# A change to a kernel

A Trainium2 kernel in raw Bass. Each change is traced through the code before it is run; then its result is given, and at the end why.

## The inputs

From the reference program:

~~~python
kernel_name = 'mk_gnn_resnorm_d4_gnn_r64_d4fde3'
~~~

The reference program's inputs, by name, type and shape:

~~~text
x: float32 [50000, 128]
src: int32 [12500]
dst: int32 [12500]
edge_attr_128: float32 [12500, 128]
edge_weight: float32 [12500]
L0_gnn_W: float32 [128, 384]
L0_gnn_b: float32 [128]
L1_gnn_W: float32 [128, 128]
L1_gnn_att_src: float32 [8, 16]
L1_gnn_att_dst: float32 [8, 16]
L1_gnn_bias: float32 [128]
L1_gnn_bn_gamma: float32 [128]
L1_gnn_bn_beta: float32 [128]
L2_gnn_W_neigh: float32 [128, 128]
L2_gnn_b_neigh: float32 [128]
L2_gnn_W_edge: float32 [128, 256]
L2_gnn_b_edge: float32 [128]
L2_gnn_W_lin: float32 [128, 256]
L2_gnn_b_lin: float32 [128]
L3_gnn_W1: float32 [128, 128]
L3_gnn_b1: float32 [128]
L3_gnn_W2: float32 [128, 128]
L3_gnn_b2: float32 [128]
L3_gnn_W3: float32 [128, 128]
L3_gnn_b3: float32 [128]
~~~

## The kernel

This version passes the check below. Parts that the changes do not touch are left out, as marked.

~~~python
from contextlib import ExitStack, contextmanager
import concourse.bass as bass
from concourse import mybir
F32 = mybir.dt.float32
BF16 = mybir.dt.bfloat16
I32 = mybir.dt.int32
ALU = mybir.AluOpType
ACT = mybir.ActivationFunctionType
AX = mybir.AxisListType
D = 128
NT = 4
ROWS = 128 * NT
GT = 4
GE = 128 * GT
# ... lines 15 to 19 left out
LOADS = 8
PER_STEP = 4
# ... lines 22 to 41 left out
def stage(nc):
    used = []
    def semaphore(name):
# ... lines 45 to 51 left out
def rounds(engine, full, slots, body, tail=None):
    whole = full // slots
# ... lines 54 to 61 left out
def staggered(engine, full, tail, slots, parts, warm=None):
# ... lines 63 to 66 left out
    def step(k, r=0):
        for lag, body, size, tail_size in parts:
            g = k - lag
            if 0 <= g < groups:
                whole = g < full
# ... lines 72 to 80 left out
def reused(g, slots=2):
    return not isinstance(g, int) or g >= slots
def edge_groups(engine, sh, *parts, slots=2):
    staggered(engine, sh["eg"], sh["tail_e"] > 0, slots, [(lag, body, GT, sh["tail_e"]) for lag, body in parts])
def edge_rings(engine, sh, *parts):
    edge_groups(engine, sh, *parts, slots=4)
def both_groups(engine, sh, edge_parts, node_parts):
# ... lines 88 to 90 left out
    turn = 4 if edge_parts else LOADS // PER_STEP
# ... lines 92 to 102 left out
    steps, first, whole = 0, 0, []
# ... lines 104 to 119 left out
def run_stages(nc, sh, edge_stage=None, node_stage=None):
# ... lines 121 to 150 left out
def edge_rows(table, g, tiles, first=0, columns=slice(None)):
# ... lines 152 to 154 left out
    def sb(name, shape, dt):
        c[name] = ctx.enter_context(nc.sbuf_tensor(name, shape, dt))
        return c[name]
# ... lines 158 to 162 left out
    sb("ident", [128, 128], F32)
    sb("identb", [128, 128], BF16)
    sb("before", [128, 128], F32)
# ... lines 166 to 190 left out
            dve.tensor_scalar(c["ident"][:, :], row, col, None, ALU.is_equal)
            dve.tensor_scalar(c["identb"][:, :], row, col, None, ALU.is_equal)
            dve.tensor_scalar(c["before"][:, :], row, col, None, ALU.is_lt)
            dve.tensor_scalar(c["above"][:, :], row, col, None, ALU.is_gt)
    return c
def sort_positions(nc, c, sh, keys):
    with stage(nc) as (ctx, semaphore):
        hi, et = sh["hi"], sh["et"]
        sorts = []
        for q, (tag, cols, row, pos, count_table) in enumerate(keys):
            def sb(name, shape, dt=F32):
                return ctx.enter_context(nc.sbuf_tensor(f"{tag}_{name}", shape, dt))
            def ps(name):
                return ctx.enter_context(nc.psum_tensor(f"{tag}_{name}", [128, 512], F32))
# ... lines 205 to 226 left out
        turned = ctx.enter_context(nc.psum_tensor("sort_turned", [128, 512], F32))
# ... lines 228 to 232 left out
        with nc.Block() as block:
            @block.sync
            def _(sp):
                for b in sorts:
                    sp.dma_start(b["key_i"][:, :], b["cols"]).then_inc(b["keys_in"], 16)
# ... lines 238 to 292 left out
            def _(act):
                for b in sorts:
                    act.wait_ge(b["counted"], et)
                    act.wait_ge(b["zeroed"], 1)
                    act.activation(b["count"][:, 0:hi], b["hist"][:, 0:hi], ACT.Copy).then_inc(b["count_out"], 1)
# ... lines 298 to 306 left out
                def take(t, s, r):
                    for b in sorts:
# ... lines 309 to 311 left out
                        act.activation(b["at_tile"][:, s, :], b["hist"][:, 0:hi], ACT.Copy).then_inc(b["table_out"], 1)
# ... lines 313 to 401 left out
def flat(tile):
    return tile.rearrange("p a b -> p (a b)")
def load_weights(nc, ctx, semaphore, c, sh, t):
    w = {}
    def sb(name, shape, dt=F32):
        w[name] = ctx.enter_context(nc.sbuf_tensor("w_" + name, shape, dt))
        return w[name]
    def sem(name):
        return semaphore("w_" + name)
# ... lines 411 to 448 left out
            def link(instruction):
                instruction.then_inc(linked, 1)
                done[0] += 1
                dve.wait_ge(linked, done[0])
# ... lines 453 to 475 left out
def norm_buffers(nc, ctx, semaphore, tag, eps, slots=2):
    def sb(name, shape):
        return ctx.enter_context(nc.sbuf_tensor(f"{tag}_{name}", shape, F32))
    nm = {"eps": eps, "stats": sb("stats", [128, slots, NT, 6]), "moments": sb("moments", [128, slots, NT, 2]),
          "dev": sb("dev", [128, slots, NT]), "inv": sb("inv", [128, slots, NT])}
    for name in ("stats_made", "moments_made", "dev_made", "inv_made", "carried"):
        nm[name] = semaphore(f"{tag}_{name}")
# ... lines 483 to 496 left out
def norm_deviation(nm, act, g, s, p, t):
    act.wait_ge(nm["moments_made"], g + 1)
    act.activation(nm["dev"][0:p, s, 0:t], nm["moments"][0:p, s, 0:t, 1], ACT.Sqrt,
                   bias=nm["eps"][0:p, :]).then_inc(nm["dev_made"], 1)
# ... lines 501 to 509 left out
def edge_rows_stage(nc, ctx, semaphore, c, sh, t, w, pos, pos_s):
    def sb(name, shape, dt=F32):
        return ctx.enter_context(nc.sbuf_tensor("p_" + name, shape, dt))
    def ps(name):
        return ctx.enter_context(nc.psum_tensor("p_" + name, [128, 512], F32))
    def sem(name):
        return semaphore("p_" + name)
# ... lines 517 to 525 left out
    cut = sb("cut", [128, sh["et"]])
# ... lines 527 to 537 left out
    hidden = sb("hidden", [128, 2, GE])
# ... lines 539 to 629 left out
    def tensor(pe):
# ... lines 631 to 637 left out
        def turn(g, k, r, tiles):
# ... lines 639 to 646 left out
        def project(g, k, r, tiles):
# ... lines 648 to 669 left out
    def scalar(act):
# ... lines 671 to 682 left out
        def decay1(g, k, r, tiles):
# ... lines 684 to 687 left out
            act.activation(soft1[:, s, 0:n], act1[:, 0:n], ACT.Abs, bias=w["l3b1"][:, :]).then_inc(abs1, 1)
            act.wait_ge(abs1, g + 1)
            act.activation(soft1[:, s, 0:n], soft1[:, s, 0:n], ACT.Exp, scale=-1.0).then_inc(exp1, 1)
        def decay2(g, k, r, tiles):
# ... lines 692 to 695 left out
            act.activation(soft2[:, s, 0:n], act2[:, 0:n], ACT.Abs).then_inc(abs2, 1)
# ... lines 697 to 708 left out
        def copies(g, k, r, tiles):
# ... lines 710 to 714 left out
            act.activation(ea_t[:, s, 0:n], turned_e[:, 0:n], ACT.Copy).then_inc(x_t_out, 1)
        def messages(g, k, r, tiles):
# ... lines 717 to 719 left out
            act.activation(row[:, k, 0:tiles, 0:128], message[:, 0:tiles * 128].rearrange("p (t f) -> p t f", f=128),
                           ACT.Copy).then_inc(message_out, 1)
# ... lines 722 to 725 left out
        def link(instruction):
            instruction.then_inc(linked, 1)
            done[0] += 1
            dve.wait_ge(linked, done[0])
# ... lines 730 to 779 left out
def dense_stage(nc, ctx, semaphore, c, sh, tag, src, dst, weight, bias_m, eps, gram=None):
    def sb(name, shape, dt=F32):
        return ctx.enter_context(nc.sbuf_tensor(f"{tag}_{name}", shape, dt))
    def ps(name):
        return ctx.enter_context(nc.psum_tensor(f"{tag}_{name}", [128, 512], F32))
    def sem(name):
        return semaphore(f"{tag}_{name}")
# ... lines 787 to 792 left out
    norm = norm_buffers(nc, ctx, semaphore, tag + "_norm", eps, 4)
    x_in = [sem(f"x_in{k}") for k in range(LOADS)]
    y_stored = [sem(f"y_stored{s}") for s in range(LOADS)]
    x_turned, x_t_out, sum_made, u_made, y_made = (
        sem(k) for k in ("x_turned", "x_t_out", "sum_made", "u_made", "y_made"))
# ... lines 798 to 811 left out
    def sync(sp):
# ... lines 813 to 819 left out
        def load(g, k, r, size):
            p, t = size
            if reused(g, LOADS):
                sp.wait_ge(u_made, g - LOADS + 1)
# ... lines 824 to 832 left out
    def tensor(pe):
# ... lines 834 to 836 left out
        def turn(g, k, r, size):
# ... lines 838 to 845 left out
        def project(g, k, r, size):
# ... lines 847 to 849 left out
            if reused(g, banks):
                pe.wait_ge(u_made, g + 1 - banks)
# ... lines 852 to 865 left out
    def scalar(act):
        def copy(g, k, r, size):
# ... lines 868 to 871 left out
            act.activation(view(x_t[:, k % 2, :], p, t), view(turned[k % banks], p, t), ACT.Copy).then_inc(x_t_out, 1)
        def deviation(g, k, r, size):
            norm_deviation(norm, act, g, k % 4, *size)
        def finish():
            if gram:
                act.wait_ge(gram_added, groups)
                act.activation(gram[1][:, :], gram_ps[:, 0:129], ACT.Copy).then_inc(x_t_out, 1)
        return [(0, copy), (3, deviation)], finish
    def vector(dve):
# ... lines 881 to 889 left out
        def add(g, k, r, size):
            p, t = size
            dve.wait_ge(sum_made, g + 1)
            dve.scalar_tensor_tensor(flat(u[0:p, k % 4, 0:t, :]), summed[k % banks][0:p, 0:t * 128], 0.0,
                                     flat(x[0:p, k, 0:t, :]), ALU.max, ALU.add).then_inc(u_made, 1)
        def stats(g, k, r, size):
            p, t = size
            dve.wait_ge(u_made, g + 1)
# ... lines 898 to 900 left out
        def invert(g, k, r, size):
            norm_invert(norm, dve, g, k % 4, *size)
        def scale(g, k, r, size):
# ... lines 904 to 909 left out
            norm_scale(norm, dve, y[0:p, s, 0:t, :], u[0:p, s, 0:t, :], g, s, p, t).then_inc(y_made, 1)
# ... lines 911 to 925 left out
def last_dense_stage(nc, ctx, semaphore, c, sh, w, src, table):
    def sb(name, shape, dt=F32):
        return ctx.enter_context(nc.sbuf_tensor("d2_" + name, shape, dt))
    def ps(name):
        return ctx.enter_context(nc.psum_tensor("d2_" + name, [128, 512], F32))
    def sem(name):
        return semaphore("d2_" + name)
# ... lines 933 to 962 left out
    def tensor(pe):
        pe.matmul(row_ps[:, :], c["onesb"][:, :], flat(w["lone_mc"][:, :, :]), start=True, stop=True) \
            .then_inc(row_made, 1)
        def turn(g, k, r, size):
# ... lines 967 to 973 left out
        def project(g, k, r, size):
# ... lines 975 to 986 left out
    def scalar(act):
        def copy(g, k, r, size):
# ... lines 989 to 992 left out
            act.activation(view(x_t[:, k % 2, :], p, t), view(turned[k % 2], p, t), ACT.Copy).then_inc(x_t_out, 1)
# ... lines 994 to 1024 left out
    def vector(dve):
        dve.wait_ge(row_made, 1)
        def invert(g, k, r, size):
# ... lines 1028 to 1066 left out
    o = {"joined": ctx.enter_context(nc.sbuf_tensor(tag + "_joined", [128, sh["ep"] + 1], BF16))}
# ... lines 1068 to 1070 left out
def order_stage(nc, inner, semaphore, c, sh, tag, o, table, first_column):
    def sb(name, shape, dt=F32):
        return inner.enter_context(nc.sbuf_tensor(f"{tag}o_{name}", shape, dt))
    def sem(name):
        return semaphore(f"{tag}o_{name}")
# ... lines 1076 to 1080 left out
    rows_in, linked, columns_made, spread, copied = (
        sem(k) for k in ("rows_in", "linked", "columns_made", "spread", "copied"))
# ... lines 1083 to 1090 left out
            def link(instruction):
                instruction.then_inc(linked, 1)
                done[0] += 1
                dve.wait_ge(linked, done[0])
# ... lines 1095 to 1104 left out
    def tensor(pe):
        def finish():
            pe.wait_ge(columns_made, 1)
            def spread_out(g, s, r, tiles):
# ... lines 1109 to 1114 left out
                last.then_inc(spread, 1)
            edge_groups(pe, sh, (0, spread_out))
        return [], finish
    def scalar(act):
        def finish():
            def copy(g, s, r, tiles):
                act.wait_ge(spread, g + 1)
                act.activation(o["joined"][:, bass.ds(g * GE, tiles * 128)], bank[:, 0:tiles * 128],
                               ACT.Copy).then_inc(copied, 1)
# ... lines 1124 to 1126 left out
def layer0_ends(nc, c, sh, t, w, o):
    with stage(nc) as (ctx, semaphore):
        def sb(name, shape, dt=F32):
            return ctx.enter_context(nc.sbuf_tensor("e0_" + name, shape, dt))
        def sem(name):
            return semaphore("e0_" + name)
# ... lines 1133 to 1141 left out
        norm = norm_buffers(nc, ctx, semaphore, "e0_norm", c["ln_eps"])
# ... lines 1143 to 1145 left out
        message_turned, x_turned, total_made, x_t_out, sum_made, u_made, y_made, at_made, issuing = (
            sem(k) for k in ("message_turned", "x_turned", "total_made", "x_t_out", "sum_made", "u_made", "y_made",
                             "at_made", "issuing"))
        with nc.Block() as block:
            @block.sync
            def _(sp):
                def load(g, k, r, tiles):
                    if reused(g, 4):
                        sp.wait_ge(u_made, g - 3)
# ... lines 1155 to 1181 left out
            def _(pe):
                def turn(g, k, r, tiles):
# ... lines 1184 to 1187 left out
                    for j in range(tiles):
                        last = pe.transpose(message_t[s][:, j * 128:(j + 1) * 128], rows[:, k, j, 0:128], c["ident"][:, :])
# ... lines 1190 to 1192 left out
                    for j in range(tiles):
                        last = pe.transpose(turned[s][:, j * 128:(j + 1) * 128], rows[:, k, j, 128:256], c["ident"][:, :])
                    last.then_inc(x_turned, 1)
                def project(g, k, r, tiles):
# ... lines 1197 to 1199 left out
                    if reused(g):
                        pe.wait_ge(u_made, g - 1)
                    pe.matmul(summed[s][:, 0:tiles * 128], c["onesb"][:, :], flat(w["b0_m"][:, 0:tiles, :]), start=True,
                              stop=False, skip_group_check=True)
                    for j in range(tiles):
                        cols = slice(j * 128, (j + 1) * 128)
                        pe.matmul(summed[s][:, cols], x_t[:, s, cols], w["w0x"][:, :], start=False, stop=True,
                                  skip_group_check=True)
                        last = pe.matmul(summed[s][:, cols], total[:, s, cols], c["ident"][:, :], start=False, stop=True,
                                         skip_group_check=True)
                    last.then_inc(sum_made, 1)
                edge_rings(pe, sh, (0, turn), (1, project))
            @block.scalar
            def _(act):
                def copy(g, k, r, tiles):
# ... lines 1215 to 1219 left out
                    act.activation(x_t[:, s, 0:n], turned[s][:, 0:n], ACT.Copy).then_inc(x_t_out, 1)
                edge_rings(act, sh, (0, copy), (2, lambda g, k, r, tiles: norm_deviation(norm, act, g, k % 2, 128, tiles)))
            @block.vector
            def _(dve):
                def sum_up(g, k, r, tiles):
# ... lines 1225 to 1231 left out
                    dve.tensor_tensor_scan(
                        total[:, s, 0:n], o["joined"][:, bass.ds(g * GE, n)], message_t[s][:, 0:n],
                        total[:, 1 - s, GE - 1:GE] if reused(g, 1) else 0.0, ALU.mult, ALU.add).then_inc(total_made, 1)
                def measure(g, k, r, tiles):
# ... lines 1236 to 1239 left out
                    dve.scalar_tensor_tensor(
                        u[:, s, 0:tiles, :], summed[s][:, 0:tiles * 128].rearrange("p (t f) -> p t f", f=128), 0.0,
                        rows[:, k, 0:tiles, 128:256], ALU.max, ALU.add).then_inc(u_made, 1)
                    dve.wait_ge(u_made, g + 1)
                    norm_measure(norm, dve, u[:, s, 0:tiles, :], g, s, 128, tiles)
                def scale(g, k, r, tiles):
# ... lines 1246 to 1249 left out
                    norm_invert(norm, dve, g, s, 128, tiles)
                    norm_scale(norm, dve, y[:, k, 0:tiles, :], u[:, s, 0:tiles, :], g, s, 128, tiles).then_inc(y_made, 1)
                edge_rings(dve, sh, (0, sum_up), (2, scale), (1, measure))
def slot_groups(sh, s, slots=2):
    return len(range(s, sh["eg"] + (1 if sh["tail_e"] else 0), slots))
def slot_tiles(sh, s, slots=2):
    return sum(sh["tail_e"] if g == sh["eg"] else GT for g in range(s, sh["eg"] + (1 if sh["tail_e"] else 0), slots))
def attention(nc, c, sh, t, w, o, mixed_all, sums):
    with stage(nc) as (ctx, semaphore):
        def sb(name, shape=None, dt=F32):
            return ctx.enter_context(nc.sbuf_tensor("at_" + name, shape or [128, 2, GE], dt))
        def sem(name):
            return semaphore("at_" + name)
        groups = sh["eg"] + (1 if sh["tail_e"] else 0)
        own_at, other_at = (sb(k, [128, 4, GT], I32) for k in ("own_at", "other_at"))
        xa, xb = sb("xa", [128, 4, GT, 128]), sb("xb", [128, 4, GT, 128])
        xa_t, xb_t = sb("xa_t"), sb("xb_t")
# ... lines 1267 to 1275 left out
        whole = inverse = scaled
        old = both = result = weighted
        sum_parts, square_parts = sb("sum_parts", [128, groups]), sb("square_parts", [128, groups])
        turned_a, turned_b, score, own_score, value0, value1, own_value0, own_value1 = (
            ctx.enter_context(nc.psum_tensor("at_" + k, [128, 512], F32))
            for k in ("turned_a", "turned_b", "score", "own_score", "value0", "value1", "own_value0", "own_value1"))
# ... lines 1282 to 1288 left out
        with nc.Block() as block:
            @block.gpsimd
            def _(pool):
                last_node = pool.to_reg(sh["n"] - 1)
                def gather(g, k, r, tiles):
# ... lines 1294 to 1301 left out
                    for j in range(tiles):
                        for to, numbers in ((xa, own_at), (xb, other_at)):
# ... lines 1304 to 1307 left out
                edge_rings(pool, sh, (0, gather))
            @block.tensor
            def _(pe):
                def turn(g, k, r, tiles):
# ... lines 1312 to 1314 left out
                    for j in range(tiles):
                        pe.transpose(turned_a[:, j * 128:(j + 1) * 128], xa[:, k, j, :], c["ident"][:, :])
                        last_ = pe.transpose(turned_b[:, j * 128:(j + 1) * 128], xb[:, k, j, :], c["ident"][:, :])
                    last_.then_inc(S["x_turned"], 1)
                def project(g, k, r, tiles):
# ... lines 1320 to 1323 left out
                    pe.matmul(score[:, 0:n], w["ws"][:, :], xb_t[:, s, 0:n], start=True, stop=False)
                    pe.matmul(score[:, 0:n], w["wd"][:, :], xa_t[:, s, 0:n], start=False, stop=True) \
# ... lines 1326 to 1328 left out
                    pe.matmul(own_score[:, 0:n], w["wsd"][:, :], xa_t[:, s, 0:n], start=True, stop=True) \
# ... lines 1330 to 1332 left out
                    pe.matmul(value[s][:, 0:n], w["w1"][:, :], xb_t[:, s, 0:n], start=True, stop=True)
                    pe.matmul(own_value[s][:, 0:n], w["w1"][:, :], xa_t[:, s, 0:n], start=True, stop=True) \
                        .then_inc(S["value_made"], 1)
                edge_rings(pe, sh, (0, turn), (1, project))
            @block.scalar
            def _(act):
                def copies(g, k, r, tiles):
# ... lines 1340 to 1343 left out
                    act.activation(xa_t[:, s, 0:n], turned_a[:, 0:n], ACT.Copy)
                    act.activation(xb_t[:, s, 0:n], turned_b[:, 0:n], ACT.Copy).then_inc(S["x_t_out"], 1)
                def masks(g, k, r, tiles):
# ... lines 1347 to 1351 left out
                    act.activation(restart[:, s, 0:n], o["joined"][:, bass.ds(g * GE, n)], ACT.Copy, scale=-NEG, bias=NEG) \
                        .then_inc(S["restart_made"], 1)
                    act.activation(last[:, k, 0:n], o["joined"][:, bass.ds(g * GE + 1, n)], ACT.Copy, scale=-1.0, bias=1.0) \
                        .then_inc(S["last_made"], 1)
                def leaks(g, k, r, tiles):
# ... lines 1357 to 1362 left out
                    act.activation(logit[:, s, 0:n], score[:, 0:n], ACT.Copy, scale=SLOPE)
                    act.activation(own[:, s, 0:n], own_score[:, 0:n], ACT.Copy, scale=SLOPE).then_inc(S["leaks_made"], 1)
# ... lines 1365 to 1379 left out
                def logs(g, k, r, tiles):
                    s, n = k % 2, tiles * 128
                    act.wait_ge(S["whole_made"], g + 1)
                    act.activation(whole[:, s, 0:n], whole[:, s, 0:n], ACT.Ln).then_inc(S["log_made"], 1)
                def invert(g, k, r, tiles):
                    s, n = k % 2, tiles * 128
                    act.wait_ge(S["log_made"], g + 1)
                    act.activation(inverse[:, s, 0:n], whole[:, s, 0:n], ACT.Exp, scale=-1.0).then_inc(S["inverse_made"], 1)
# ... lines 1388 to 1393 left out
                edge_rings(act, sh, (0, copies), (1, leaks), (3, logs), (3, invert), (2, exps), (0, masks), (5, square))
            @block.vector
            def _(dve):
# ... lines 1397 to 1430 left out
                def mix(g, k, r, tiles):
# ... lines 1432 to 1458 left out
                    dve.scalar_tensor_tensor(whole[:, s, 0:n], scaled[:, s, 0:n], SOFTMAX_EPS, keep_own[:, s, 0:n],
# ... lines 1460 to 1474 left out
                edge_rings(dve, sh, (0, weigh), (2, divide), (1, mix))
# ... lines 1476 to 1479 left out
def batch_norm(nc, c, sh, w, gram, sums, out):
    with stage(nc) as (ctx, semaphore):
        def sb(name, shape):
            return ctx.enter_context(nc.sbuf_tensor("bn_" + name, shape, F32))
        def sem(name):
            return semaphore("bn_" + name)
# ... lines 1486 to 1490 left out
        linked, product, product_out, reduced, reduced_out, var_made, dev_made, columns, spread = (
            sem(k) for k in ("linked", "product", "product_out", "reduced", "reduced_out", "var_made", "dev_made", "columns", "spread"))
        with nc.Block() as block:
            @block.tensor
            def _(pe):
# ... lines 1496 to 1500 left out
                pe.matmul(a[:, 128:256], scale_all[:, :], c["ident"][:, :], start=True, stop=True)
                pe.matmul(a[:, 256:384], shift_all[:, :], c["ident"][:, :], start=True, stop=True).then_inc(spread, 1)
            @block.scalar
            def _(act):
                act.wait_ge(var_made, 1)
                act.activation(dev[:, :], var[:, :], ACT.Sqrt, bias=bn_eps[:, :]).then_inc(dev_made, 1)
            @block.vector
            def _(dve):
                done = [0]
                def link(instruction):
                    instruction.then_inc(linked, 1)
                    done[0] += 1
                    dve.wait_ge(linked, done[0])
# ... lines 1514 to 1535 left out
                dve.wait_ge(spread, 1)
# ... lines 1537 to 1539 left out
def layer1_ends(nc, c, sh, t, o, mixed, bn):
    with stage(nc) as (ctx, semaphore):
        def sb(name, shape, dt=F32):
            return ctx.enter_context(nc.sbuf_tensor("e1_" + name, shape, dt))
        def sem(name):
            return semaphore("e1_" + name)
# ... lines 1546 to 1549 left out
        turned = [ctx.enter_context(nc.psum_tensor(f"e1_turned{k}", [128, 512], F32)) for k in range(2)]
        norm = norm_buffers(nc, ctx, semaphore, "e1_norm", c["ln_eps4"])
        rows_in = [sem("rows_in0"), sem("rows_in1")]
        scattered = [sem("scattered0"), sem("scattered1")]
        active_made, turn_made, u_made, y_made, at_made, issuing = (
            sem(k) for k in ("active_made", "turn_made", "u_made", "y_made", "at_made", "issuing"))
        with nc.Block() as block:
            @block.sync
            def _(sp):
                def load(g, s, r, tiles):
                    if reused(g):
                        sp.wait_ge(u_made, g - 1)
# ... lines 1562 to 1564 left out
            def _(act):
                def activate(g, s, r, tiles):
# ... lines 1567 to 1569 left out
                    act.activation(active[:, s, 0:n], mixed[:, bass.ds(g * GE, n)], ACT.Relu,
                                   bias=bn["shift"][:, :], scale=bn["scale"][:, :]).then_inc(active_made, 1)
                edge_groups(act, sh, (0, activate), (1, lambda g, s, r, tiles: norm_deviation(norm, act, g, s, 128, tiles)))
            @block.tensor
            def _(pe):
                def turn(g, s, r, tiles):
                    pe.wait_ge(active_made, g + 1)
                    if reused(g):
                        pe.wait_ge(u_made, g - 1)
                    for j in range(tiles):
                        last = pe.transpose(turned[s][:, j * 128:(j + 1) * 128], active[:, s, j * 128:(j + 1) * 128],
                                            c["ident"][:, :])
                    last.then_inc(turn_made, 1)
                edge_groups(pe, sh, (0, turn))
            @block.vector
            def _(dve):
                def measure(g, s, r, tiles):
# ... lines 1587 to 1590 left out
                    dve.tensor_tensor(flat(u[:, s, 0:tiles, :]), turned[s][:, 0:tiles * 128],
                                      flat(rows[:, s, 0:tiles, :]), ALU.add).then_inc(u_made, 1)
                    dve.wait_ge(u_made, g + 1)
                    norm_measure(norm, dve, u[:, s, 0:tiles, :], g, s, 128, tiles)
                def scale(g, s, r, tiles):
# ... lines 1596 to 1598 left out
                    norm_invert(norm, dve, g, s, 128, tiles)
                    norm_scale(norm, dve, y[:, s, 0:tiles, :], u[:, s, 0:tiles, :], g, s, 128, tiles).then_inc(y_made, 1)
# ... lines 1601 to 1612 left out
                out=table, out_offset=bass.IndirectOffsetOnAxis(ap=at[:, s, j:j + 1], axis=0),
                in_=y[:, s, j, :], in_offset=None, bounds_check=last_node, oob_is_err=False) \
                .then_inc(scattered[s], 16)
    edge_groups(pool, sh, (0, scatter))
    for s in range(2):
        pool.wait_ge(scattered[s], 16 * slot_tiles(sh, s))
# ... lines 1619 to 1632 stand in the diff
    linked, spread_made, product, z_made, log_made, chained = (
        sem(k) for k in ("linked", "spread_made", "product", "z_made", "log_made", "chained"))
    def tensor(pe):
        pe.matmul(products[:, 0:128], w["w2n"][:, :], w["w2l_b"][:, :], start=True, stop=True)
        pe.matmul(products[:, 128:256], c["ones"][:, :], w["l3w3"][:, :], start=True, stop=True)
        pe.wait_ge(spread_made, 1)
        pe.matmul(products[:, 256:384], spread[:, :], w["w2l_b"][:, :], start=True, stop=True) \
            .then_inc(product, 1)
        return [], None
    def scalar(act):
        act.wait_ge(z_made, 1)
        act.activation(size[:, :], z[:, :], ACT.Abs).then_inc(chained, 1)
        act.wait_ge(chained, 1)
        act.activation(decayed[:, :], size[:, :], ACT.Exp, scale=-1.0).then_inc(chained, 1)
        act.wait_ge(chained, 2)
        act.activation(logged[:, :], decayed[:, :], ACT.Ln, scale=0.5, bias=half[:, :]).then_inc(log_made, 1)
        return [], None
    def vector(dve):
        done = [0]
        def link(instruction):
            instruction.then_inc(linked, 1)
            done[0] += 1
            dve.wait_ge(linked, done[0])
        dve.memset(half[:, :], 0.5)
# ... lines 1657 to 1664 stand in the diff
            link(dve.tensor_scalar(total[:, :], total[:, :], 1.0 / D, None, ALU.mult))
            link(dve.tensor_scalar(out[:, :], rows[:, :], total[:, 0:1], None, ALU.subtract))
        centre(w["wz"], whole)
        centre(centred, bz)
        bias_parts(dve, link, w, centred, w["bz_mc"])
        dve.wait_ge(log_made, 1)
        link(dve.scalar_tensor_tensor(lone[:, :], z[:, :], 0.0, logged[:, :], ALU.max, ALU.add))
        bias_parts(dve, link, w, lone, w["lone_m"])
        centre(centred, lone)
        bias_parts(dve, link, w, centred, w["lone_mc"])
        return [], None
    return {"tensor": tensor, "scalar": scalar, "vector": vector}
def layer2_ends(nc, c, sh, t, w, o):
    with stage(nc) as (ctx, semaphore):
        def sb(name, shape, dt=F32):
            return ctx.enter_context(nc.sbuf_tensor("e2_" + name, shape, dt))
        def sem(name):
# ... lines 1682 to 1689 stand in the diff
        u, u2, rows = sb("u", [128, 2, GT, 128]), sb("u2", [128, 2, GT, 128]), sb("rows", [128, 4, GT, 2 * D])
        y, y2 = rows[:, :, :, 0:D], rows[:, :, :, D:2 * D]
        turned_a, turned_b, h_ps, gap_ps, own_ps, new_ps, out_ps, lone_ps = (
            ctx.enter_context(nc.psum_tensor("e2_" + k, [128, 512], F32))
            for k in ("turned_a", "turned_b", "h_ps", "gap_ps", "own_ps", "new_ps", "out_ps", "lone_ps"))
        norm, norm2 = norm_buffers(nc, ctx, semaphore, "e2_norm", c["ln_eps"]), norm_buffers(nc, ctx, semaphore, "e2_norm2", c["ln_eps"])
        gathered = [sem(f"gathered{k}") for k in range(4)]
        scattered = [sem(f"scattered{k}") for k in range(4)]
        (at_made, x_turned, x_t_out, h_made, h_out, new_made, new_out, seg_made, count_made, num_made, inv_made,
         mean_made, out_made, u_made, y_made, u2_made, y2_made, lone_made, put_made, issuing) = (sem(k) for k in (
             "at_made", "x_turned", "x_t_out", "h_made", "h_out", "new_made", "new_out", "seg_made", "count_made",
             "num_made", "inv_made", "mean_made", "out_made", "u_made", "y_made", "u2_made", "y2_made", "lone_made",
             "put_made", "issuing"))
        log_made = sem("log_made")
        with nc.Block() as block:
            @block.gpsimd
            def _(pool):
                last_node = pool.to_reg(sh["n"] - 1)
                def gather(g, k, r, tiles):
                    if reused(g, 4):
                        pool.wait_ge(gathered[k], r * 32 * GT)
                    row_numbers(pool, own_at, k, tiles, o["own_at"], g, at_made)
                    row_numbers(pool, other_at, k, tiles, o["other_at"], g, at_made)
# ... lines 1713 to 1719 stand in the diff
                            pool.indirect_dma_start(
                                out=to[:, k, j, :], out_offset=None, in_=t["x2"],
                                in_offset=bass.IndirectOffsetOnAxis(ap=numbers[:, k, j:j + 1], axis=0),
                                bounds_check=last_node, oob_is_err=False).then_inc(gathered[k], 16)
                def scatter(g, k, r, tiles):
# ... lines 1725 to 1736 left out
                edge_rings(pool, sh, (0, gather), (6, scatter))
# ... lines 1738 to 1740 left out
            def _(pe):
                pe.matmul(lone_ps[:, :], c["onesb"][:, :], flat(w["lone_m"][:, :, :]), start=True, stop=True) \
                    .then_inc(lone_made, 1)
                def turn(g, k, r, tiles):
# ... lines 1745 to 1748 left out
                    for j in range(tiles):
                        pe.transpose(turned_a[:, j * 128:(j + 1) * 128], xa[:, k, j, :], c["ident"][:, :])
                        last = pe.transpose(turned_b[:, j * 128:(j + 1) * 128], xb[:, k, j, :], c["ident"][:, :])
                    last.then_inc(x_turned, 1)
                def project(g, k, r, tiles):
                    s = k % 2
                    n = tiles * 128
                    pe.wait_ge(x_t_out, g + 1)
                    if reused(g, 1):
# ... lines 1758 to 1766 stand in the diff
                    n = tiles * 128
# ... lines 1768 to 1775 stand in the diff
                    pe.wait_ge(mean_made, g + 1)
                    if reused(g, 1):
                        pe.wait_ge(u_made, g)
                    pe.matmul(out_ps[:, 0:tiles * 128], c["onesb"][:, :], flat(w["b2l_m"][:, 0:tiles, :]), start=True,
# ... lines 1780 to 1800 stand in the diff
                    act.wait_ge(count_made, g + 1)
                    if reused(g, 1):
                        act.wait_ge(inv_made, g)
                    act.activation(log_count[:, 0:n], count[:, s, 0:n], ACT.Ln).then_inc(log_made, 1)
                def invert(g, k, r, tiles):
                    n = tiles * 128
                    act.wait_ge(log_made, g + 1)
# ... lines 1808 to 1827 stand in the diff
                def aggregate(g, k, r, tiles):
                    s = k % 2
                    n = tiles * 128
                    joined = o["joined"][:, bass.ds(g * GE, n)]
                    if reused(g, 1):
                        dve.wait_ge(count_made, g)
                        dve.wait_ge(mean_made, g)
                    if reused(g):
                        dve.wait_ge(log_made, g - 1)
                    dve.tensor_tensor_scan(count[:, s, 0:n], joined, c["ones"][:, 0:1].to_broadcast([128, n]),
                                           count[:, 1 - s, GE - 1:GE] if reused(g, 1) else 0.0,
                                           ALU.mult, ALU.add).then_inc(count_made, 1)
# ... lines 1840 to 1846 stand in the diff
                    dve.wait_ge(h_made, g + 1)
                    dve.scalar_tensor_tensor(numerator[:, 0:n], own_ps[:, 0:n], w["b2n"][:, :], seg_sum[:, s, 0:n],
                                             ALU.add, ALU.add).then_inc(num_made, 1)
                    dve.wait_ge(num_made, g + 1)
                    dve.wait_ge(inv_made, g + 1)
                    if reused(g):
                        dve.wait_ge(out_made, g - 1)
                    dve.tensor_tensor(mean[:, s, 0:n], numerator[:, 0:n], inverse[:, 0:n], ALU.mult) \
                        .then_inc(mean_made, 1)
                def measure(g, k, r, tiles):
                    s = k % 2
# ... lines 1858 to 1865 stand in the diff
                    s = k % 2
                    if reused(g):
                        dve.wait_ge(u2_made, g - 1)
                    if reused(g, 4):
                        dve.wait_ge(scattered[k], r * 16 * GT)
                    norm_invert(norm, dve, g, s, 128, tiles)
                    norm_scale(norm, dve, y[:, k, 0:tiles, :], u[:, s, 0:tiles, :], g, s, 128, tiles).then_inc(y_made, 1)
                def measure2(g, k, r, tiles):
# ... lines 1874 to 1880 left out
                    norm_measure(norm2, dve, u2[:, s, 0:tiles, :], g, s, 128, tiles)
                def scale2(g, k, r, tiles):
# ... lines 1883 to 1885 left out
                    norm_invert(norm2, dve, g, s, 128, tiles)
                    norm_scale(norm2, dve, y2[:, k, 0:tiles, :], u2[:, s, 0:tiles, :], g, s, 128, tiles).then_inc(y2_made, 1)
                edge_rings(dve, sh, (0, aggregate), (1, measure), (2, scale), (2, measure2), (3, scale2))
def layer3_ends(nc, c, sh, t, w, o):
    with stage(nc) as (ctx, semaphore):
        def sb(name, shape, dt=F32):
            return ctx.enter_context(nc.sbuf_tensor("e3_" + name, shape, dt))
        def sem(name):
            return semaphore("e3_" + name)
        own_at, other_at, at = (sb(k, [128, 4, GT], I32) for k in ("own_at", "other_at", "at"))
        xa, xb = sb("xa", [128, 4, GT, 128]), sb("xb", [128, 4, GT, 128])
# ... lines 1897 to 1899 left out
        size, decayed, logged = sb("size", [128, GE]), sb("decayed", [128, GE]), sb("logged", [128, GE])
        z, u, y = sb("z", [128, 2, GT, 128]), sb("u", [128, 2, GT, 128]), sb("y", [128, 4, GT, 128])
        half = sb("half", [128, 1])
        turned, out_ps = (ctx.enter_context(nc.psum_tensor("e3_" + k, [128, 512], F32)) for k in ("turned", "out_ps"))
        norm = norm_buffers(nc, ctx, semaphore, "e3_norm", c["ln_eps"])
# ... lines 1905 to 1910 left out
        (at_made, half_made, message_made, message_turned, times_made, restart_made, product_made, out_made, size_made,
         decay_made, log_made, z_made, u_made, y_made, put_made, issuing) = (sem(k) for k in (
             "at_made", "half_made", "message_made", "message_turned", "times_made", "restart_made", "product_made",
             "out_made", "size_made", "decay_made", "log_made", "z_made", "u_made", "y_made", "put_made", "issuing"))
        with nc.Block() as block:
            @block.sync
            def _(sp):
# ... lines 1918 to 1922 left out
                edge_rings(sp, sh, (0, load))
            @block.gpsimd
            def _(pool):
                last_half = pool.to_reg(2 * sh["n"] - 1)
                pool.wait_ge(doubled, 3)
                def gather(g, k, r, tiles):
# ... lines 1929 to 1933 left out
                    if reused(g, 4):
                        pool.wait_ge(message_made, g - 3)
                        pool.wait_ge(u_made, g - 3)
                    pool.sem_inc(issuing, 1)
                    for j in range(tiles):
                        for to, numbers in ((xa, own_at), (xb, other_at)):
# ... lines 1940 to 1955 left out
                edge_rings(pool, sh, (0, gather), (5, scatter))
# ... lines 1957 to 1959 left out
            def _(pe):
                def turn(g, k, r, tiles):
# ... lines 1962 to 1965 left out
                    for j in range(tiles):
                        last = pe.transpose(turned[:, j * 128:(j + 1) * 128], message[:, s, j, :], c["ident"][:, :])
                    last.then_inc(message_turned, 1)
                def project(g, k, r, tiles):
# ... lines 1970 to 1973 left out
                    pe.matmul(out_ps[:, 0:tiles * 128], c["onesb"][:, :], flat(w["l3b3_m"][:, 0:tiles, :]), start=True,
                              stop=False, skip_group_check=True)
                    for j in range(tiles):
                        cols = slice(j * 128, (j + 1) * 128)
                        last = pe.matmul(out_ps[:, cols], product[:, s, cols], w["l3w3"][:, :], start=False, stop=True,
                                         skip_group_check=True)
                    last.then_inc(out_made, 1)
                edge_rings(pe, sh, (0, turn), (1, project))
            @block.scalar
            def _(act):
                act.wait_ge(half_made, 1)
                def softplus(g, k, r, tiles):
                    n = tiles * 128
                    act.wait_ge(out_made, g + 1)
                    if reused(g, 1):
                        act.wait_ge(decay_made, g)
                    act.activation(size[:, 0:n], out_ps[:, 0:n], ACT.Abs).then_inc(size_made, 1)
# ... lines 1991 to 1993 left out
                    act.activation(decayed[:, 0:n], size[:, 0:n], ACT.Exp, scale=-1.0).then_inc(decay_made, 1)
# ... lines 1995 to 1997 left out
                    act.activation(logged[:, 0:n], decayed[:, 0:n], ACT.Ln, scale=0.5, bias=half[:, :]) \
                        .then_inc(log_made, 1)
                edge_rings(act, sh, (0, softplus), (1, lambda g, k, r, tiles: norm_deviation(norm, act, g, k % 2, 128, tiles)))
            @block.vector
            def _(dve):
# ... lines 2003 to 2006 left out
                def multiply(g, k, r, tiles):
# ... lines 2008 to 2012 left out
                    dve.tensor_tensor(flat(message[:, s, 0:tiles, :]), flat(xb[:, k, 0:tiles, :]),
                                      flat(factor[:, k, 0:tiles, :]), ALU.mult).then_inc(message_made, 1)
                def product_up(g, k, r, tiles):
# ... lines 2016 to 2020 left out
                    dve.tensor_tensor(times[:, 0:n], turned[:, 0:n], o["joined"][:, bass.ds(g * GE, n)], ALU.mult) \
# ... lines 2022 to 2026 left out
                    if reused(g):
                        dve.wait_ge(out_made, g - 1)
# ... lines 2029 to 2031 left out
                def measure(g, k, r, tiles):
                    s = k % 2
                    dve.wait_ge(out_made, g + 1)
                    dve.wait_ge(log_made, g + 1)
                    if reused(g):
                        dve.wait_ge(u_made, g - 1)
                    dve.scalar_tensor_tensor(flat(z[:, s, 0:tiles, :]), out_ps[:, 0:tiles * 128], 0.0,
                                             logged[:, 0:tiles * 128], ALU.max, ALU.add).then_inc(z_made, 1)
# ... lines 2040 to 2042 left out
                    dve.tensor_tensor(flat(u[:, s, 0:tiles, :]), flat(z[:, s, 0:tiles, :]),
                                      flat(xa[:, k, 0:tiles, :]), ALU.add).then_inc(u_made, 1)
                    dve.wait_ge(u_made, g + 1)
                    norm_measure(norm, dve, u[:, s, 0:tiles, :], g, s, 128, tiles)
                def scale(g, k, r, tiles):
# ... lines 2048 to 2050 left out
                    norm_invert(norm, dve, g, s, 128, tiles)
                    norm_scale(norm, dve, y[:, k, 0:tiles, :], u[:, s, 0:tiles, :], g, s, 128, tiles).then_inc(y_made, 1)
                edge_rings(dve, sh, (0, multiply), (1, product_up), (2, measure), (3, scale))
def program(nc, t, n, edge_tiles, pads):
    sh = shapes(n, edge_tiles, pads)
    with stage(nc) as (ctx, semaphore):
        c = constants(nc, ctx, semaphore, sh)
        w = load_weights(nc, ctx, semaphore, c, sh, t)
        pos_d = ctx.enter_context(nc.sbuf_tensor("pos_d", [128, sh["et"]], I32))
        pos_s = ctx.enter_context(nc.sbuf_tensor("pos_s", [128, sh["et"]], I32))
        gram = ctx.enter_context(nc.sbuf_tensor("gram", [128, 129], F32))
        sums = ctx.enter_context(nc.sbuf_tensor("sums", [128, 2], F32))
        bn = {"scale": ctx.enter_context(nc.sbuf_tensor("scale", [128, 1], F32)),
              "shift": ctx.enter_context(nc.sbuf_tensor("shift", [128, 1], F32)),
              "w1": ctx.enter_context(nc.sbuf_tensor("w1_scaled", [128, 128], F32)),
              "shift_m": ctx.enter_context(nc.sbuf_tensor("shift_m", [128, NT, 128], BF16))}
# ... lines 2067 to 2077 left out
        with stage(nc) as (inner, semaphore):
            mixed = inner.enter_context(nc.sbuf_tensor("mixed", [128, sh["ep"]], F32))
# ... lines 2080 to 2093 left out
def kernel(**inputs):
# ... lines 2095 to 2101 left out
    tiles = -(-e // 128)
# ... lines 2103 to 2120 left out
    squares = {"w0x": w0[0:128], "w0s": w0[128:256], "w0e": w0[256:384], "w1": a["L1_gnn_W"],
               "w2n": a["L2_gnn_W_neigh"], "w2n_t": a["L2_gnn_W_neigh"].T, "w2e_a": we[0:128], "w2e_b": we[128:256],
               "w2l_a": wl[0:128], "w2l_b": wl[128:256],
               "l3w1": a["L3_gnn_W1"], "l3w2": a["L3_gnn_W2"], "l3w3": a["L3_gnn_W3"]}
    vectors = {"b0": "L0_gnn_b", "b2n": "L2_gnn_b_neigh", "b2e": "L2_gnn_b_edge", "b2l": "L2_gnn_b_lin",
# ... lines 2126 to 2134 left out
    sh = shapes(n, tiles, pad)
# ... lines 2136 to 2147 left out
~~~

## The check

Each version is built for the chip and then run in the instruction-level simulator with its race detector on. The run must end, and the outputs must be finite and agree with the reference within bounds. A version can fail by a data race, a semaphore race, a deadlock, NaN or inf, wrong values, a read of memory that it has not written, or a refusal by the build. The simulator fills memory that was never written with NaN and refuses most reads of bytes that still belong to an earlier tile.

## Change 1, to the kernel above

~~~diff
--- before.py
+++ after.py
@@ -1619,14 +1619,15 @@
 def compose_buffers(nc, ctx, w):
     for name in ("bz_mc", "lone_m", "lone_mc"):
         w[name] = ctx.enter_context(nc.sbuf_tensor("w_" + name, [128, NT, 128], BF16))
-    w["wz"] = ctx.enter_context(nc.sbuf_tensor("w_wz", [128, 128], F32))
+    for name in ("wz", "w2l_r"):
+        w[name] = ctx.enter_context(nc.sbuf_tensor("w_" + name, [128, 128], F32))
 def compose_stage(nc, inner, semaphore, c, w):
     def sb(name):
         return inner.enter_context(nc.sbuf_tensor("co_" + name, [128, 128], F32))
     def sem(name):
         return semaphore("co_" + name)
-    spread, bz, z, size, decayed, logged, lone, raised, whole, centred = (
-        sb(k) for k in ("spread", "bz", "z", "size", "decayed", "logged", "lone", "raised", "whole", "centred"))
+    spread, bz, z, size, decayed, logged, lone, whole, centred = (
+        sb(k) for k in ("spread", "bz", "z", "size", "decayed", "logged", "lone", "whole", "centred"))
     total = inner.enter_context(nc.sbuf_tensor("co_total", [128, 1], F32))
     half = inner.enter_context(nc.sbuf_tensor("co_half", [128, 1], F32))
     products = inner.enter_context(nc.psum_tensor("co_products", [128, 512], F32))
@@ -1657,8 +1658,8 @@
         dve.tensor_scalar(spread[:, :], c["ones"][:, :], w["b2n"][:, :], None, ALU.mult).then_inc(spread_made, 1)
         dve.wait_ge(product, 1)
         dve.tensor_tensor(z[:, :], products[:, 128:256], w["l3b3"][:, :], ALU.add).then_inc(z_made, 1)
-        link(dve.tensor_tensor(raised[:, :], w["w2l_a"][:, :], c["ident"][:, :], ALU.add))
-        link(dve.tensor_tensor(whole[:, :], products[:, 0:128], raised[:, :], ALU.add))
+        link(dve.tensor_tensor(w["w2l_r"][:, :], w["w2l_a"][:, :], c["ident"][:, :], ALU.add))
+        link(dve.tensor_tensor(whole[:, :], products[:, 0:128], w["w2l_r"][:, :], ALU.add))
         link(dve.tensor_tensor(bz[:, :], products[:, 256:384], w["b2l"][:, :], ALU.add))
         def centre(out, rows):
             link(dve.tensor_reduce(total[:, :], rows[:, :], AX.X, ALU.add))
@@ -1682,8 +1683,8 @@
             return semaphore("e2_" + name)
         own_at, other_at, at = (sb(k, [128, 4, GT], I32) for k in ("own_at", "other_at", "at"))
         xa, xb = sb("xa", [128, 4, GT, 128]), sb("xb", [128, 4, GT, 128])
-        xa_t, xb_t = sb("xa_t", [128, 2, GE]), sb("xb_t", [128, 2, GE])
-        h_other, gap, new_h = sb("h_other", [128, GE]), sb("gap", [128, GE]), sb("new_h", [128, GE])
+        xa_t, xb_t = sb("xa_t", [128, 4, GE]), sb("xb_t", [128, 2, GE])
+        h_other, gap, new_h = (sb(k, [128, 2, GE]) for k in ("h_other", "gap", "new_h"))
         seg_sum, count = sb("seg_sum", [128, 2, GE]), sb("count", [128, 2, GE])
         numerator, inverse, log_count = (sb(k, [128, GE]) for k in ("numerator", "inverse", "log_count"))
         mean = sb("mean", [128, 2, GE])
@@ -1713,7 +1714,6 @@
                     pool.wait_ge(at_made, 2 * g + 2)
                     if reused(g, 4):
                         pool.wait_ge(x_turned, g - 3)
-                        pool.wait_ge(u_made, g - 3)
                     pool.sem_inc(issuing, 1)
                     for j in range(tiles):
                         for to, numbers in ((xa, own_at), (xb, other_at)):
@@ -1758,9 +1758,9 @@
                         pe.wait_ge(h_out, g)
                         pe.wait_ge(num_made, g)
                     pe.matmul(h_ps[:, 0:n], w["w2n_t"][:, :], xb_t[:, s, 0:n], start=True, stop=True)
-                    pe.matmul(gap_ps[:, 0:n], w["w2n_t"][:, :], xa_t[:, s, 0:n], start=True, stop=False)
+                    pe.matmul(gap_ps[:, 0:n], w["w2n_t"][:, :], xa_t[:, k, 0:n], start=True, stop=False)
                     pe.matmul(gap_ps[:, 0:n], w["w2n_neg"][:, :], xb_t[:, s, 0:n], start=False, stop=True)
-                    pe.matmul(own_ps[:, 0:n], w["w2n_t"][:, :], xa_t[:, s, 0:n], start=True, stop=True) \
+                    pe.matmul(own_ps[:, 0:n], w["w2n_t"][:, :], xa_t[:, k, 0:n], start=True, stop=True) \
                         .then_inc(h_made, 1)
                 def edge(g, k, r, tiles):
                     s = k % 2
@@ -1768,8 +1768,8 @@
                     pe.wait_ge(h_out, g + 1)
                     if reused(g, 1):
                         pe.wait_ge(new_out, g)
-                    pe.matmul(new_ps[:, 0:n], w["w2e_a"][:, :], h_other[:, 0:n], start=True, stop=False)
-                    pe.matmul(new_ps[:, 0:n], w["w2e_b"][:, :], gap[:, 0:n], start=False, stop=True) \
+                    pe.matmul(new_ps[:, 0:n], w["w2e_a"][:, :], h_other[:, s, 0:n], start=True, stop=False)
+                    pe.matmul(new_ps[:, 0:n], w["w2e_b"][:, :], gap[:, s, 0:n], start=False, stop=True) \
                         .then_inc(new_made, 1)
                 def combine(g, k, r, tiles):
                     s = k % 2
@@ -1780,21 +1780,23 @@
                               stop=False, skip_group_check=True)
                     for j in range(tiles):
                         cols = slice(j * 128, (j + 1) * 128)
-                        pe.matmul(out_ps[:, cols], xa_t[:, s, cols], w["w2l_a"][:, :], start=False, stop=True,
+                        pe.matmul(out_ps[:, cols], xa_t[:, k, cols], w["w2l_r"][:, :], start=False, stop=True,
                                   skip_group_check=True)
                         last = pe.matmul(out_ps[:, cols], mean[:, s, cols], w["w2l_b"][:, :], start=False, stop=True,
                                          skip_group_check=True)
                     last.then_inc(out_made, 1)
-                edge_rings(pe, sh, (0, turn), (1, project), (2, combine), (1, edge))
+                edge_rings(pe, sh, (0, turn), (1, project), (2, edge), (3, combine))
             @block.scalar
             def _(act):
                 def copies(g, k, r, tiles):
                     s = k % 2
                     n = tiles * 128
                     act.wait_ge(x_turned, g + 1)
-                    if reused(g):
-                        act.wait_ge(out_made, g - 1)
-                    act.activation(xa_t[:, s, 0:n], turned_a[:, 0:n], ACT.Copy)
+                    if reused(g, 4):
+                        act.wait_ge(out_made, g - 3)
+                    if reused(g):
+                        act.wait_ge(h_made, g - 1)
+                    act.activation(xa_t[:, k, 0:n], turned_a[:, 0:n], ACT.Copy)
                     act.activation(xb_t[:, s, 0:n], turned_b[:, 0:n], ACT.Copy).then_inc(x_t_out, 1)
                 def logs(g, k, r, tiles):
                     s, n = k % 2, tiles * 128
@@ -1808,20 +1810,22 @@
                     if reused(g, 1):
                         act.wait_ge(mean_made, g)
                     act.activation(inverse[:, 0:n], log_count[:, 0:n], ACT.Exp, scale=-1.0).then_inc(inv_made, 1)
+                def hidden(g, k, r, tiles):
+                    s, n = k % 2, tiles * 128
+                    act.wait_ge(h_made, g + 1)
+                    if reused(g):
+                        act.wait_ge(new_made, g - 1)
+                    act.activation(h_other[:, s, 0:n], h_ps[:, 0:n], ACT.Identity, bias=w["b2n"][:, :])
+                    act.activation(gap[:, s, 0:n], gap_ps[:, 0:n], ACT.Abs).then_inc(h_out, 1)
                 def edge(g, k, r, tiles):
-                    n = tiles * 128
-                    act.wait_ge(h_made, g + 1)
-                    if reused(g, 1):
-                        act.wait_ge(new_made, g)
-                    act.activation(h_other[:, 0:n], h_ps[:, 0:n], ACT.Identity, bias=w["b2n"][:, :])
-                    act.activation(gap[:, 0:n], gap_ps[:, 0:n], ACT.Abs).then_inc(h_out, 1)
+                    s, n = k % 2, tiles * 128
                     act.wait_ge(new_made, g + 1)
-                    if reused(g, 1):
-                        act.wait_ge(seg_made, g)
-                    act.activation(new_h[:, 0:n], new_ps[:, 0:n], ACT.Identity, bias=w["b2e"][:, :]).then_inc(new_out, 1)
-                edge_rings(act, sh, (0, copies), (1, edge), (1, logs), (1, invert),
-                           (2, lambda g, k, r, tiles: norm_deviation(norm, act, g, k % 2, 128, tiles)),
-                           (3, lambda g, k, r, tiles: norm_deviation(norm2, act, g, k % 2, 128, tiles)))
+                    if reused(g):
+                        act.wait_ge(seg_made, g - 1)
+                    act.activation(new_h[:, s, 0:n], new_ps[:, 0:n], ACT.Identity, bias=w["b2e"][:, :]).then_inc(new_out, 1)
+                edge_rings(act, sh, (0, copies), (1, hidden), (2, edge), (1, logs), (1, invert),
+                           (3, lambda g, k, r, tiles: norm_deviation(norm, act, g, k % 2, 128, tiles)),
+                           (4, lambda g, k, r, tiles: norm_deviation(norm2, act, g, k % 2, 128, tiles)))
             @block.vector
             def _(dve):
                 dve.wait_ge(lone_made, 1)
@@ -1840,7 +1844,7 @@
                     dve.wait_ge(new_out, g + 1)
                     if reused(g, 1):
                         dve.wait_ge(seg_made, g)
-                    dve.tensor_tensor_scan(seg_sum[:, s, 0:n], joined, new_h[:, 0:n],
+                    dve.tensor_tensor_scan(seg_sum[:, s, 0:n], joined, new_h[:, s, 0:n],
                                            seg_sum[:, 1 - s, GE - 1:GE] if reused(g, 1) else 0.0,
                                            ALU.mult, ALU.add).then_inc(seg_made, 1)
                     dve.wait_ge(seg_made, g + 1)
@@ -1858,8 +1862,7 @@
                     dve.wait_ge(out_made, g + 1)
                     if reused(g):
                         dve.wait_ge(y_made, g - 1)
-                    dve.tensor_tensor(flat(u[:, s, 0:tiles, :]), out_ps[:, 0:tiles * 128],
-                                      flat(xa[:, k, 0:tiles, :]), ALU.add).then_inc(u_made, 1)
+                    dve.tensor_copy(flat(u[:, s, 0:tiles, :]), out_ps[:, 0:tiles * 128]).then_inc(u_made, 1)
                     dve.wait_ge(u_made, g + 1)
                     norm_measure(norm, dve, u[:, s, 0:tiles, :], g, s, 128, tiles)
                 def scale(g, k, r, tiles):
~~~

### Trace

**1. The diff in order.**
- `compose_buffers`: `w["w2l_r"]`, [128,128] F32, joins `w["wz"]` in the outer context.
- `compose_stage`: `raised` is dropped; its sum now goes to `w["w2l_r"]` and is read back for `whole`.
- `layer2_ends` buffers: `xa_t` goes from 2 to 4 slots. `h_other`, `gap` and `new_h` go from 1 to 2.
- Pool `gather`: `pool.wait_ge(u_made, g - 3)` is removed.
- PE `project`: `xa_t` is indexed by `k`. PE `edge`: `h_other` and `gap` are indexed by `s`.
- PE `combine`: `xa_t` by `k`, weight `w2l_r`. PE ring: `(0, turn), (1, project), (2, edge), (3, combine)`.
- ACT `copies`: waits become `out_made, g - 3` and `h_made, g - 1`. The old `edge` splits into `hidden` (lag 1) and `edge` (lag 2). The deviations move to lags 3 and 4.
- DVE: the scan reads `new_h[:, s]`; `measure` copies `out_ps` instead of adding `xa`.

**2. Is `w2l_r` written before it is read, and does it carry the right sum?** The writer is `link(dve.tensor_tensor(w["w2l_r"][:, :], w["w2l_a"][:, :], c["ident"][:, :], ALU.add))`. `link` waits for its own increment, so the next DVE read of it is ordered. The layer 2 matmul computes `xa @ (w2l_a + I)`, which equals the old product plus `xa`, so replacing the add by `tensor_copy` keeps the algebra. Both operands are F32 SBUF. The buffer is entered in `ctx`, as `wz` is. The calls in `program` that order the two stages are left out, so nothing further is claimed there.

**3. May `gather` overwrite `xa` without the `u_made` wait?** The readers of `xa[:, k]` were the transposes and the old `measure`. The new `measure` reads only `out_ps`, so the transposes remain. For g = 4, slot 0, `pool.wait_ge(x_turned, 1)` waits for turn(0), whose last transpose increments after both tables are read. The Trainium skill's tensor engine page says matmuls complete in program order, so the last increment covers the earlier ones. This closes.

**4. Slots of `xa_t` and `xb_t`.** copies(4) rewrites `xa_t[:, 0]`; its last reader is combine(0), and `out_made >= 1` covers that. copies(2) rewrites `xb_t[:, 0]`, read by project(0); `h_made >= 1` is raised by the last matmul of project(0). A middle trip, g = 9: `xa_t` slot 1 needs `out_made >= 6`, which is combine(5), the previous user of that slot. Both are covered.

**5. Slots of `h_other`, `gap` and `new_h`.** hidden(2) waits for `new_made >= 1`, which is edge(0), the reader of slot 0. ACT edge(2) waits for `seg_made >= 1`, which is the scan of group 0. For `new_ps`, PE edge(1) waits for `new_out >= 1`. The data guards hold.

**6. Is the new order on PE compatible with the waits?** `staggered` runs `for lag, body, size, tail_size in parts:` with `g = k - lag`, so each step issues the bodies in listed order. PE therefore issues:
- step 0: turn(0)
- step 1: turn(1), project(0)
- step 2: turn(2), project(1), edge(0)
- step 3: turn(3), project(2), edge(1), combine(0)

In the old list `(1, project), (2, combine), (1, edge)`, edge(0) was issued at step 1, before project(1). Now it comes after project(1). The question is whether project(1) waits on anything that follows edge(0).

**7. The waits of project(1).** It executes `pe.wait_ge(x_t_out, 2)`. Then, under `if reused(g, 1):`, come `pe.wait_ge(h_out, 1)` and `pe.wait_ge(num_made, 1)`, both unchanged. `x_t_out` = 2 comes from copies(1) at ACT step 1. copies(1) has no reuse wait, because `reused(1)` and `reused(1, 4)` are false. `h_out` = 1 comes from hidden(0), also at ACT step 1, which needs only `h_made >= 1` from project(0). Neither blocks. That leaves `num_made >= 1`.

**8. Who raises `num_made` to 1?** DVE aggregate(0) does so with `numerator`, which reads `own_ps` and `seg_sum`. In program order before it stand `dve.wait_ge(new_out, g + 1)`, that is `new_out >= 1`, then the `seg_sum` scan, `dve.wait_ge(seg_made, g + 1)` and `dve.wait_ge(h_made, g + 1)`. No other printed increment of `num_made` exists.

**9. Who raises `new_out` to 1?** ACT edge(0) at ACT step 2, after `act.wait_ge(new_made, 1)`. `new_made` is raised only by the second matmul of PE edge(0). PE edge(0) stands behind project(1) on the same queue. The chain closes on itself:
- PE project(1) waits for DVE numerator(0);
- DVE aggregate(0) waits for ACT edge(0);
- ACT edge(0) waits for PE edge(0);
- PE edge(0) is behind PE project(1).

The engine instruction carries its wait in an in-order stream. The Trainium skill's tensor engine page allows only LDWEIGHTS to be pulled ahead while matmuls stay in program order, so edge(0) cannot pass project(1).

**10. Can timing or the ACT order free it?** At ACT step 1, logs(0) and invert(0) need `count_made >= 1`, which aggregate(0) raises before its `new_out` wait, so ACT reaches step 2. There copies(2) needs `x_turned >= 3` from turn(2), issued before project(1), and `h_made >= 1`, already met. hidden(1) then needs `h_made >= 2`, which is project(1) itself. So ACT stops even before edge(0): hidden(1) waits for project(1), and edge(0) stands behind it. That closes a second cycle, through the same `num_made` wait. No schedule avoids either.

**11. Does the cycle need more than one group?** It appears when project(1) exists, that is with more than 512 edge rows. If the groups run in a hardware loop, the unrolled first steps or the loop body keep the same order and the same waits.

**12. Remaining places.** The deviations at lags 3 and 4 follow DVE `measure` (lag 1) and `measure2` (lag 2). Later ordering is never reached. SBUF grows by about 10 KiB in this stage; the total cannot be formed, because the size of `joined` and other buffers is not printed. `tensor_copy` from PSUM to F32 SBUF is legal.

**13. Weighing.** The buffer changes hold up under their guards. The moved PE `edge` breaks against the kept `num_made` wait in `project`, and the stop is certain at the second group on every schedule. The forecast is a deadlock in `layer2_ends`, with PE at project(1), ACT at hidden(1) and DVE at the `new_out` wait of aggregate(0). The main doubt is a space refusal.

Verdict before the run: it deadlocks (chance of passing: 4 in 100).

### Result

The version deadlocked.

~~~text
DeadlockException: Deadlock detected!
simulate(): machine quiescent with 33 timeline(s) still parked — deadlock:
  core 0 I-13813: parked on SemWait { wait: SyncWait { sync_type: semaphore, id: 136, ant_name: Some("e2_y_made"), wait_mode: sem_ge_imm, wait_value: Some(1), wait_reg: None }, receive_overhead_ns: 8 }
  core 0 I-14272: parked on SemWait { wait: SyncWait { sync_type: semaphore, id: 131, ant_name: Some("e2_num_made"), wait_mode: sem_ge_imm, wait_value: Some(1), wait_reg: None }, receive_overhead_ns: 29 }
  core 0 I-14697: parked on SemWait { wait: SyncWait { sync_type: semaphore, id: 125, ant_name: Some("e2_h_made"), wait_mode: sem_ge_imm, wait_value: Some(2), wait_reg: None }, receive_overhead_ns: 8 }
[cut]
~~~

## Trying a fix

Steps 7 to 10 found it: the park on e2_num_made at 1 is project(1), the park on e2_h_made at 2 is hidden(1). The list is cut. Only own_ps needs num_made; its matmul and wait belong in PE edge, keeping project ahead.

~~~diff
--- before.py
+++ after.py
@@ -1757,9 +1757,7 @@
                     if reused(g, 1):
                         pe.wait_ge(h_out, g)
-                        pe.wait_ge(num_made, g)
                     pe.matmul(h_ps[:, 0:n], w["w2n_t"][:, :], xb_t[:, s, 0:n], start=True, stop=True)
                     pe.matmul(gap_ps[:, 0:n], w["w2n_t"][:, :], xa_t[:, k, 0:n], start=True, stop=False)
-                    pe.matmul(gap_ps[:, 0:n], w["w2n_neg"][:, :], xb_t[:, s, 0:n], start=False, stop=True)
-                    pe.matmul(own_ps[:, 0:n], w["w2n_t"][:, :], xa_t[:, k, 0:n], start=True, stop=True) \
+                    pe.matmul(gap_ps[:, 0:n], w["w2n_neg"][:, :], xb_t[:, s, 0:n], start=False, stop=True) \
                         .then_inc(h_made, 1)
                 def edge(g, k, r, tiles):
@@ -1769,4 +1767,6 @@
                     if reused(g, 1):
                         pe.wait_ge(new_out, g)
+                        pe.wait_ge(num_made, g)
+                    pe.matmul(own_ps[:, 0:n], w["w2n_t"][:, :], xa_t[:, k, 0:n], start=True, stop=True)
                     pe.matmul(new_ps[:, 0:n], w["w2e_a"][:, :], h_other[:, s, 0:n], start=True, stop=False)
                     pe.matmul(new_ps[:, 0:n], w["w2e_b"][:, :], gap[:, s, 0:n], start=False, stop=True) \
~~~

project(1) now needs only x_t_out and h_out, so edge(0) follows and new_out reaches 1. The numerator sees own_ps complete through new_made and new_out, and edge(1) waits for num_made before rewriting it. The xa_t slot stays until out_made. The new risk is that own_ps is ordered through ScalarE rather than directly; left-out norm waits could also hide a second fault. Tracing several groups found no further cycle, so a pass is likely. Chance of passing: 87 in 100.

The patched version passed the check.

The run confirms that the deadlock is gone; the patched version was not run on a chip. The patch cures the fault: the `own_ps` matmul moves behind `project` of the next group, with the `num_made` wait that guards its bank, and the new lags and buffers stay. It gives up making the own product in `project`, one step earlier. The numerator's read of `own_ps` is now ordered only through `new_made` and `new_out`, since `h_made` no longer covers it; the passing run had the race detector on and reported no race.

## Why change 1 failed

The code's list order decides the case, with the tensor engine page of the Trainium skill: matmuls start and complete in program order, and only LDWEIGHTS may be pulled ahead. The ScalarE queue is strict FIFO. Before the change both engines had group 0's edge work at step 1, ahead of `project(1)`, so its `num_made` wait could be met. A chip would hang as well (not run).

The trace in hindsight. The forecast was right, and by the right cause. Steps 6 to 10 decided it: the order on PE, the kept `num_made` wait, and the ACT order with `hidden(1)` ahead of `edge(0)`. Both cycles run through that wait of `project(1)`, so moving it with the `own_ps` matmul opened both. Step 2 left the stage order in `program` open, and step 3 rested on the unseen opening of `measure2` not reading `xa`; the patched version keeps both, which supports them. The doubt about space is settled: the build ran; and the wait for `e2_h_made` at 2 shows a second group.

To carry over. When a body moves to a later lag in a software-pipelined ring, follow every kept wait of the next group's bodies to its producer and check that no link of that chain is now issued behind the waiter, or behind an instruction that itself waits for the waiter, on each engine separately.
